# A change to a kernel

A Trainium2 kernel in Tile for eight cores. Each change is traced through the code before it is run; then its result is given, and at the end why.

## The inputs

From the reference program:

~~~python
kernel_name = 'mk_prb_d1_jaxref_r4_728603'
~~~

The reference program's inputs, by name, type and shape, before any split over the cores:

~~~text
L0_attn_x: bfloat16 [16, 1024, 256]
L0_attn_log_A: bfloat16 [256, 32]
L0_attn_B_w: bfloat16 [32, 256]
L0_attn_B_b: bfloat16 [32]
L0_attn_C_w: bfloat16 [32, 256]
L0_attn_C_b: bfloat16 [32]
L0_attn_D_skip: bfloat16 [256]
L0_attn_dt_w: bfloat16 [256, 256]
L0_attn_dt_b: bfloat16 [256]
L0_ffn_wg: bfloat16 [256, 8]
L0_ffn_w1: bfloat16 [8, 256, 1024]
L0_ffn_b1: bfloat16 [8, 1024]
L0_ffn_w2: bfloat16 [8, 1024, 256]
L0_ffn_b2: bfloat16 [8, 256]
~~~

## The kernel

This version passes the check below. Parts that the changes do not touch are left out, as marked.

~~~python
import numpy as np
import concourse.bass as bass
import concourse.tile as tile
from concourse import mybir
from concourse.kernels.custom_comms.mesh import tile_mesh_allgather_device
BF = mybir.dt.bfloat16
F32 = mybir.dt.float32
I32 = mybir.dt.int32
U32 = mybir.dt.uint32
ACTF = mybir.ActivationFunctionType
OP = mybir.AluOpType
AX = mybir.AxisListType
NCORE = 8
S = 1024
D = 256
NST = 32
E = 8
H = 1024
NT = 16
CAP = 4096
NSLOT_T = 39
NG = 4
GN = NST // NG
def input_shard_spec():
    return {"L0_attn_x": (("core_a", "core_b", "hbm"), None, None)}
def kernel(tc: tile.TileContext, ins: dict, outs: list) -> None:
    nc = tc.nc
# ... lines 28 to 34 stand in the diff
    iota8_d = nc.inline_tensor(np.arange(8, dtype=np.float32)[None, :], name="c_iota8")
    iotaj_d = nc.inline_tensor(
        np.repeat(np.arange(40, dtype=np.float32), 8)[None, :], name="c_iotaj"
    )
    before_d = nc.inline_tensor(np.tril(np.ones((8, 8), np.float32), -1), name="c_before")
    from contextlib import ExitStack
    with ExitStack() as stk:
        cst = stk.enter_context(tc.tile_pool(name="cst", bufs=1))
        big = stk.enter_context(tc.tile_pool(name="big", bufs=1))
        tmp = stk.enter_context(tc.tile_pool(name="tmp", bufs=2))
        rep = stk.enter_context(tc.tile_pool(name="rep", bufs=GN + 2))
        lop = stk.enter_context(tc.tile_pool(name="lop", bufs=3))
        ysp = stk.enter_context(tc.tile_pool(name="ysp", bufs=2 * NG + 1))
        ffp = stk.enter_context(tc.tile_pool(name="ffp", bufs=2))
        dr = stk.enter_context(tc.tile_pool(name="dr", bufs=1, space=bass.MemoryType.DRAM))
        psU = stk.enter_context(tc.psum_pool(name="psU", bufs=2))
        psY = stk.enter_context(tc.psum_pool(name="psY", bufs=1))
        psM = stk.enter_context(tc.psum_pool(name="psM", bufs=2))
# ... lines 53 to 67 stand in the diff
        nc.gpsimd.affine_select(
# ... lines 69 to 115 stand in the diff
        bcT = cst.tile([128, 2, 64], BF, name="bcT")
        pt = mtile([128, 2, D], BF)
        for k in range(2):
            for m in range(2):
                nc.tensor.transpose(pt[:, k, m * 128 : (m + 1) * 128], dtw[:, m, k * 128 : (k + 1) * 128], ident[:])
        nc.scalar.copy(wT[:], pt[:])
        pt = mtile([128, 2, 64], BF)
# ... lines 123 to 136 stand in the diff
            for i in range(lo, hi):
                st = tmp.tile([128, nc.vector.BN_STATS_DIM], F32, name="bnst", bufs=8)
                nc.vector.bn_stats(st[:], x_sb[:, i, :])
                sts.append(st)
            for i in range(lo, hi):
                nc.vector.bn_aggr(mv[:, i, :], sts[i - lo][:])
            lv = tmp.tile([128, 8], F32, name="lv")
            nc.scalar.activation(lv[:, 0 : hi - lo], mv[:, lo:hi, 1], ACTF.Ln, bias=eps[:])
            nc.scalar.activation(rstd[:, lo:hi], lv[:, 0 : hi - lo], ACTF.Exp, scale=-0.5)
        def normalise(lo, hi):
            for i in range(lo, hi):
                nc.vector.tensor_scalar(
                    xn[:, i, :], x_sb[:, i, :], mv[:, i, 0:1], rstd[:, i : i + 1], OP.subtract, OP.mult
                )
        def flip(dst, src, lo):
            p = mtile([128, 2, 512], BF)
            for k in range(2):
                for j in range(4):
                    nc.tensor.transpose(
                        p[:, k, j * 128 : (j + 1) * 128], src[:, lo + j, k * 128 : (k + 1) * 128], ident[:]
                    )
            nc.scalar.copy(dst[:, :, lo * 128 : (lo + 4) * 128], p[:])
        dt = big.tile([128, 2, NT * 128], F32, name="dt")
        wTok = big.tile([128, NT, D], BF, name="wTok")
        b_sb = big.tile([128, NT, NST], BF, name="b_sb")
        c_dram = [dr.tile([NST, S], BF, name="c_dram%d" % s) for s in range(2)]
        def proj_b(s, nb):
            pb = mtile([128, 4, NST])
            lo = s * 8 + nb * 4
            for j in range(4):
                for k in range(2):
                    nc.tensor.matmul(
                        pb[:, j, :],
                        lhsT=xnT[:, k, (lo + j) * 128 : (lo + j + 1) * 128],
                        rhs=bcT[:, k, 0:32],
                        start=k == 0,
                        stop=k == 1,
                    )
            nc.vector.tensor_tensor(
# ... lines 176 to 182 stand in the diff
                    nc.tensor.matmul(
                        pc[:],
                        lhsT=bcT[:, k, 32:64],
                        rhs=xnT[:, k, s * 1024 + nb * 512 : s * 1024 + (nb + 1) * 512],
# ... lines 187 to 196 stand in the diff
            for k in range(2):
                nc.tensor.matmul(
                    z[:], lhsT=wT[:, k, hf * 128 : (hf + 1) * 128], rhs=xnT[:, k, cols], start=k == 0, stop=k == 1
                )
            a = tmp.tile([128, 512], F32, name="sp_a")
            r = tmp.tile([128, 512], F32, name="sp_r")
            nc.scalar.activation(a[:], z[:], ACTF.Abs, bias=dtb_f[:, hf : hf + 1])
            if eng is nc.vector:
                nc.vector.tensor_scalar(r[:], z[:], dtb_f[:, hf : hf + 1], 0.0, OP.add, OP.max)
            else:
                nc.scalar.activation(r[:], z[:], ACTF.Relu, bias=dtb_f[:, hf : hf + 1])
            return a, r
        def dt_f(s, hf, nb, eng, a, r):
            cols = slice(s * 1024 + nb * 512, s * 1024 + (nb + 1) * 512)
            nc.scalar.activation(a[:], a[:], ACTF.Exp, scale=-1.0)
            nc.scalar.activation(a[:], a[:], ACTF.Ln, bias=1.0)
            eng.tensor_tensor(dt[:, hf, cols], r[:], a[:], OP.add)
            w = tmp.tile([128, 512], BF, name="w")
            eng.tensor_tensor(w[:], dt[:, hf, cols], xnT[:, hf, cols], OP.mult)
            return w
        def proj_w(s, hf, nb, w):
            p = mtile([128, 4, 128], BF)
            for j in range(4):
                nc.tensor.transpose(p[:, j, :], w[:, j * 128 : (j + 1) * 128], ident[:])
            lo = s * 8 + nb * 4
            nc.scalar.copy(wTok[:, lo : lo + 4, hf * 128 : (hf + 1) * 128], p[:])
        y_parts = {}
        reps = {}
        cost = {"P": 0.0, "D": 0.0}
        def rep_load(s, n):
            nc.sync.dma_start(
                out=reps[s, n][0][:],
                in_=c_dram[s][n : n + 1, :].partition_broadcast(128).rearrange("p o t -> p (o t)"),
            )
        def rep_tiles(s, n, load=True):
            cr = rep.tile([128, 1024], BF, name="cr")
            dg = rep.tile([128, 8, 128], BF, name="dg")
            nc.gpsimd.affine_select(
                out=dg[:],
                in_=b_sb[:, s * 8 : (s + 1) * 8, n : n + 1].to_broadcast([128, 8, 128]),
                pattern=[[0, 8], [1, 128]],
                compare_op=OP.is_equal,
                fill=0.0,
                base=0,
                channel_multiplier=-1,
            )
            cost["P"] += 1.05
            reps[s, n] = cr, dg
# ... lines 245 to 253 left out
        for lo, hi in CUTS:
            units += [(1, NG - 1, hf, (NG - 1) * GN + q, lo, hi) for hf in range(2) for q in range(GN)]
            ends.append(len(units) - 1)
        NU = len(units)
        carry = cst.tile([128, 2 * GN], BF, name="carry")
        y_last = {}
        ab, uu, hh, hcs, ys_ps = {}, {}, {}, {}, {}
        def emit_a(i):
            s, g, hf, n, lo, hi = units[i]
            t = lop.tile([128, 1024], F32, name="ab", tag="abar", bufs=4)
            nc.scalar.activation(
                t[:, 0 : hi - lo], dt[:, hf, s * 1024 + lo : s * 1024 + hi], ACTF.Exp, scale=negA[:, hf, n : n + 1]
            )
            ab[i] = t
# ... lines 268 to 280 left out
        def emit_s(i):
            s, g, hf, n, lo, hi = units[i]
            w = hi - lo
            h = lop.tile([128, 1024], BF, name="h", tag="h", bufs=4)
            c = hf * GN + n % GN
            nc.vector.tensor_tensor_scan(
                h[:, 0:w], ab.pop(i)[:, 0:w], uu.pop(i)[:, 0:w],
                0.0 if lo == 0 else carry[:, c : c + 1], OP.mult, OP.add,
            )
            if hi < 1024:
                nc.vector.tensor_copy(carry[:, c : c + 1], h[:, w - 1 : w])
                cost["D"] += 0.06
            hh[i] = h
            cost["D"] += 0.06 + 2.133 * w / 1024
        def emit_h(i, eng):
            s, g, hf, n, lo, hi = units[i]
            w = hi - lo
            hc = lop.tile([128, 1024], BF, name="hc", tag="hc", bufs=4)
            eng.tensor_tensor(hc[:, 0:w], hh.pop(i)[:, 0:w], reps[s, n][0][:, lo:hi], OP.mult)
            hcs[i] = hc
        def emit_n(i):
            s, g, hf, n, lo, hi = units[i]
            q = n - g * GN
            w = hi - lo
            blocks = [(b, min(b + 512, w)) for b in range(0, w, 512)]
            if q == 0:
                ys_ps[0] = [psY.tile([128, 512], F32, name="y%d" % nb) for nb in range(len(blocks))]
            hc = hcs.pop(i)
            for nb, (b0, b1) in enumerate(blocks):
                nc.tensor.matmul(
                    ys_ps[0][nb][:, 0 : b1 - b0], lhsT=ident[:], rhs=hc[:, b0:b1],
                    start=q == 0, stop=q == GN - 1,
                )
            if q == GN - 1:
                ys = ysp.tile([128, 1024], BF, name="ys")
                for nb, (b0, b1) in enumerate(blocks):
                    nc.scalar.copy(ys[:, b0:b1], ys_ps[0][nb][:, 0 : b1 - b0])
                if w == 1024:
                    y_parts[s, hf, g] = ys
                else:
                    for j in range(lo // 128, hi // 128):
                        y_last[hf, j] = ys[:, j * 128 - lo : (j + 1) * 128 - lo]
        gate = cst.tile([128, NT, 2], F32, name="gate")
        slot = cst.tile([128, NT, 2], I32, name="slot")
        te = cst.tile([1, 40], I32, name="te")
        xd = dr.tile([40 * 128, D], BF, name="xd")
        od = dr.tile([40 * 128, D], BF, name="od")
# ... lines 328 to 338 stand in the diff
                in_=zero[:].unsqueeze(1).to_broadcast([128, 10, 1024]),
            )
            R["xT"] = big.tile([128, 2, NT * 128], BF, name="xT", tag="xT")
        def router_1():
            xT = R["xT"]
            pl = mtile([128, NT + 1, E])
            for j in range(NT):
                for k in range(2):
                    nc.tensor.matmul(
                        pl[:, j, :], lhsT=xT[:, k, j * 128 : (j + 1) * 128], rhs=wg[:, k, :], start=k == 0, stop=k == 1
# ... lines 349 to 354 stand in the diff
            t1 = r_tile("t1", sh)
            nc.vector.tensor_tensor(
                t1[:], mv[:, :, 0:1].to_broadcast(sh), cs[:].unsqueeze(1).to_broadcast(sh), OP.mult
            )
            nc.vector.tensor_tensor(lg[:], pl[:, 0:NT, :], t1[:], OP.subtract)
            nc.vector.tensor_tensor(lg[:], lg[:], rstd[:].unsqueeze(2).to_broadcast(sh), OP.mult)
            r_tile("mx", [128, NT, 8])
            r_tile("ix", [128, NT, 8], U32)
            cost["D"] += 0.9
        def router_2(lo):
            for j in range(lo, lo + 8):
                nc.vector.max(R["mx"][:, j, :], R["lg"][:, j, :])
            for j in range(lo, lo + 8):
                nc.vector.max_index(R["ix"][:, j, :], R["mx"][:, j, :], R["lg"][:, j, :])
            cost["D"] += 1.25
        def router_3():
            mx, ix = R["mx"], R["ix"]
            ed = r_tile("ed", [128, NT])
            nc.vector.tensor_tensor(ed[:], mx[:, :, 1], mx[:, :, 0], OP.subtract)
            nc.scalar.activation(ed[:], ed[:], ACTF.Exp)
            ixf = r_tile("ixf", [128, NT, 2])
            nc.vector.tensor_copy(ixf[:], ix[:, :, 0:2])
            mask = r_tile("mask", sh4, BF)
            for k in range(2):
                nc.vector.tensor_tensor(
# ... lines 380 to 388 stand in the diff
            nc.tensor.matmul(pp[:, 0, :, :].rearrange("p i c -> p (i c)"), lhsT=upper[:], rhs=mflat, start=True, stop=True)
            nc.tensor.matmul(pp[:, 1, :, :].rearrange("p i c -> p (i c)"), lhsT=ones[:], rhs=mflat, start=True, stop=True)
            tot = r_tile("tot", [128, NT, 2 * E])
            pre = r_tile("pre", sh4)
            nc.scalar.copy(tot[:], pp[:, 1, :, :])
# ... lines 394 to 400 stand in the diff
                nc.vector.tensor_copy(nx[:, 0:stp, :], cum[:, 0:stp, :])
                nc.vector.tensor_tensor(nx[:, stp:, :], cum[:, stp:, :], cum[:, : NT - stp, :], OP.add)
                cum = nx
            grand = r_tile("grand", [128, 2, E])
            nc.vector.tensor_copy(grand[:], cum[:, NT - 1, :].rearrange("p (k e) -> p k e", k=2))
            pref = pre[:].rearrange("p i k e -> p i (k e)")
            nc.vector.tensor_tensor(pref, pref, cum[:], OP.add)
            nc.vector.tensor_tensor(pref, pref, tot[:], OP.subtract)
            every = r_tile("every", [128, 8, 2 * E])
            tile_mesh_allgather_device(
                tc, every[:], grand[:].rearrange("p k e -> p (k e)"), "R p f -> S p R f", replica_groups=groups
            )
            cost["D"] += 2.3
        def router_5():
            grand, pre, mask = R["grand"], R["pre"], R["mask"]
            ne = r_tile("ne", [128, E])
            nc.vector.tensor_tensor(ne[:], grand[:, 0, :], grand[:, 1, :], OP.add)
            nc.vector.tensor_scalar(ne[:], ne[:], 127.0, None, OP.add)
            nti = r_tile("nti", [128, E], I32)
            nc.vector.tensor_copy(nti[:], ne[:])
            nc.vector.tensor_single_scalar(nti[:], nti[:], 7, OP.arith_shift_right)
            ntf = r_tile("ntf", [128, E])
            nc.vector.tensor_copy(ntf[:], nti[:])
            one8 = r_tile("one8", [128, E])
            nc.vector.memset(one8[:], 1.0)
            inc = r_tile("inc", [128, E])
            nc.vector.tensor_tensor_scan(inc[:], one8[:], ntf[:], 0.0, OP.mult, OP.add)
            off = r_tile("off", [128, 2, E])
            nc.vector.tensor_tensor(off[:, 0, :], inc[:], ntf[:], OP.subtract)
            nc.vector.tensor_scalar(off[:, 0, :], off[:, 0, :], 128.0, None, OP.mult)
            nc.vector.tensor_tensor(off[:, 1, :], off[:, 0, :], grand[:, 0, :], OP.add)
            t2 = tmp.tile(sh4, F32, name="t2", tag="cum0", bufs=1)
            nc.vector.tensor_tensor(t2[:], pre[:], off[:].unsqueeze(1).to_broadcast(sh4), OP.add)
            nc.vector.tensor_tensor(t2[:], t2[:], mask[:], OP.mult)
# ... lines 435 to 442 stand in the diff
            nc.vector.tensor_copy(te[:], tef[:])
            cost["D"] += 3.0
        scattered = []
        def scatter(j):
            for k in range(2):
                w = nc.gpsimd.indirect_dma_start(
                    out=xd[:, :],
                    out_offset=bass.IndirectOffsetOnAxis(ap=slot[:, j, k : k + 1].bitcast(U32), axis=0),
                    in_=xn[:, j, :],
                    in_offset=None,
                )
                tc.declare_no_dep(w.ins, group="scatter", reason="the slots of two scatters differ")
                tc.add_to_no_dep_group("scatter", w.ins)
                scattered.append(w)
# ... lines 457 to 463 stand in the diff
                gp[:].rearrange("p k e -> p (k e)"), tv[:].rearrange("p r c -> p c r"), axis=AX.X, op=OP.add
            )
            all0 = r_tile("all0", [128, E])
            nc.vector.tensor_reduce(all0[:], every[:, :, 0:E].rearrange("p r e -> p e r"), axis=AX.X, op=OP.add)
            nc.vector.tensor_tensor(gp[:, 1, :], gp[:, 1, :], all0[:], OP.add)
            nc.vector.tensor_tensor(pre[:], pre[:], gp[:].unsqueeze(1).to_broadcast(sh4), OP.add)
            nc.vector.tensor_tensor(pre[:], pre[:], mask[:], OP.mult)
            loc = r_tile("loc", [128, NT, 2])
            nc.vector.tensor_reduce(loc[:], pre[:], axis=AX.X, op=OP.add)
            nc.vector.tensor_scalar(loc[:], loc[:], float(CAP), None, OP.is_lt)
            nc.vector.tensor_tensor(gate[:, :, 0], den[:], loc[:, :, 0], OP.mult)
            nc.vector.tensor_tensor(ed[:], ed[:], den[:], OP.mult)
# ... lines 476 to 518 stand in the diff
                start=True, stop=False, skip_group_check=True,
            )
            for c in range(4):
                for k in range(2):
# ... lines 523 to 536 stand in the diff
                nc.tensor.matmul(p[:], lhsT=hT[:, c, :], rhs=w2s[:, c, :], start=False, stop=c == 7)
            o = ffp.tile([128, D], BF, name="o_sb")
            nc.scalar.copy(o[:], p[:])
            nc.sync.dma_start(out=od[j * 128 : (j + 1) * 128, :], in_=o[:])
        of = {}
# ... lines 542 to 566 stand in the diff
                nc.tensor.matmul(
                    p[:, hf * 128 : (hf + 1) * 128], lhsT=xnT[:, hf, i * 128 : (i + 1) * 128], rhs=diagD[:, hf, :],
                    start=False, stop=False, skip_group_check=True,
                )
            for hf in range(2):
                for g in gs:
                    nc.tensor.matmul(
                        p[:, hf * 128 : (hf + 1) * 128],
                        lhsT=y_parts[s, hf, g][:, j * 128 : (j + 1) * 128],
                        rhs=ident[:],
                        start=False, stop=hf == 1 and g == gs[-1], skip_group_check=True,
                    )
            nc.scalar.copy(of[s][:, j, :], p[:])
        def experts(i, more):
            s, j = divmod(i, 8)
            p = mtile([128, D])
            if more:
                nc.tensor.matmul(p[:], lhsT=ident[:], rhs=of[s][:, j, :], start=True, stop=False, skip_group_check=True)
            for k in range(2):
                go, dgt = gath.pop((i, k))
                nc.tensor.matmul(
                    p[:], lhsT=dgt[:], rhs=go[:], start=k == 0 and not more, stop=k == 1, skip_group_check=True
                )
            nc.scalar.copy(of[s][:, j, :], p[:])
        def total_last(j):
            p = mtile([128, D])
            nc.tensor.matmul(p[:], lhsT=ident[:], rhs=of[1][:, j, :], start=True, stop=False, skip_group_check=True)
            for hf in range(2):
                nc.tensor.matmul(
                    p[:, hf * 128 : (hf + 1) * 128],
                    lhsT=y_last[hf, j],
                    rhs=ident[:],
                    start=False, stop=hf == 1, skip_group_check=True,
                )
            nc.scalar.copy(of[1][:, j, :], p[:])
        def send(s, pr):
            every = ffp.tile([128, NCORE, 2 * D], BF, name="every", tag="w12")
            tile_mesh_allgather_device(
                tc, every[:], of[s][:, 2 * pr : 2 * pr + 2, :].rearrange("p j d -> p (j d)"),
                "R p f -> S p R f", replica_groups=groups,
            )
            o4 = out[:, :, :].rearrange("(r s) (j p) d -> s j p r d", s=2, p=128)
            for q in range(2):
                nc.sync.dma_start(out=o4[s, 2 * pr + q], in_=every[:, :, q * D : (q + 1) * D])
        ET = mybir.EngineType
        todo = {}
# ... lines 613 to 647 stand in the diff
                    ws[hf, nb] = dt_f(1, hf, nb, nc.gpsimd, *dt_z(1, hf, nb, nc.gpsimd))
                    cost["P"] += 2.5
                at(steps, dt1)
                at(steps + 4, lambda hf=hf, nb=nb: proj_w(1, hf, nb, ws.pop((hf, nb))))
                steps += 4
        at(steps + 2, proj_b, 1, 0)
# ... lines 654 to 668 stand in the diff
            at(G0 + j + 3, experts, j, j < 8)
# ... lines 670 to 675 stand in the diff
                at(e + 3, total_last, j)
            for pr in range(lo // 256, hi // 256):
                at(e + 3, send, 1, pr)
        with tc.manual_schedule(engines={ET.PE, ET.Activation, ET.DVE, ET.Pool}):
            V = nc.vector
# ... lines 681 to 686 stand in the diff
            flip(xnT, xn, 4)
            proj_b(0, 0)
            proj_w(0, 0, 0, w00)
            z01 = dt_z(0, 0, 1, V)
            proj_b(0, 1)
            w01 = dt_f(0, 0, 1, V, *z01)
            for n in range(GN):
                rep_tiles(0, n, load=False)
            emit_a(0)
            proj_w(0, 0, 1, w01)
            emit_u(0)
            emit_a(1)
            proj_c(0)
            for n in range(GN):
                rep_load(0, n)
            emit_u(1)
            emit_a(2)
            cost["P"] = 4.0
            cost["D"] = 0.0
            late = []
            lag = []
            for i in range(NU):
                w = (units[i][5] - units[i][4]) / 1024
                emit_s(i)
                for fn in late:
                    fn()
                late = []
                if cost["P"] + 2.08 * w <= cost["D"] + 1.0:
                    emit_h(i, nc.gpsimd)
                    cost["P"] += 0.07 + 2.01 * w
# ... lines 717 to 724 stand in the diff
                    emit_u(i + 2)
                q = i % (2 * GN)
                nxt = i // (2 * GN) + 1
                if nxt < 2 * NG:
                    s2, g2 = divmod(nxt, NG)
                    if 5 <= q < 7:
# ... lines 731 to 737 stand in the diff
            emit_n(NU - 2)
            emit_n(NU - 1)
            for i in sorted(todo):
                for fn, args in todo[i]:
                    fn(*args)
~~~

## The check

Each version is built for the chip and then run in the instruction-level simulator with its race detector on. The run must end, and the outputs must be finite and agree with the reference within bounds. A version can fail by a data race, a semaphore race, a deadlock, NaN or inf, wrong values, a read of memory that it has not written, or a refusal by the build. The simulator fills memory that was never written with NaN and refuses most reads of bytes that still belong to an earlier tile. Tile gives a tile its slot at its first write; tiles of one tag take their slots in the order in which the code first writes them, while other ready work may be reordered; a deadlock over slots is found when the kernel is built. The race detector takes semaphore waits and drains, with what follows from them, as order. Queue order serves between TensorE's matmuls and transposes, except in the row-tile case below; on another engine it does not order a compute instruction's write after an earlier compute instruction's read, whatever the distance. It also counts as data races, when nothing orders them, two engines on one PSUM bank and 32-partition quadrant, reads included; two matmuls from different row tiles of one tiling mode into one bank and quadrant; and two Pool instructions in which different Q7 cores both read or both write the same 16 partitions, the cores being counted from each operand's start partition. A wait on an engine's compute instruction covers its earlier compute instructions. Most reads of SBUF or PSUM bytes last written under another tensor's name are refused, padding included.

## Change 1, to the kernel above

~~~diff
--- before.py
+++ after.py
@@ -28,7 +28,6 @@
     x = ins["L0_attn_x"]
     out = outs[0]
     groups = [list(range(NCORE))]
-    upper_d = nc.inline_tensor(np.triu(np.ones((128, 128), np.float32), 1), name="c_upper")
     sel_d = nc.inline_tensor(
         np.kron(np.eye(8, dtype=np.float32), np.ones((1, 128), np.float32)), name="c_sel"
     )
@@ -53,15 +52,47 @@
         def mtile(shape, dt=F32):
             return psM.tile(shape, dt, name="m", tag="m")
         nc.scalar.preload_act_table_set("natural_log_exp_and_others")
-        x_sb = big.tile([128, NT, D], BF, name="x_sb")
-        for s in range(2):
-            for q in range(2):
-                eng = nc.sync if q == 0 else nc.scalar
-                lo = s * 8 + q * 4
-                eng.dma_start(
-                    out=x_sb[:, lo : lo + 4, :],
-                    in_=x[s, q * 512 : (q + 1) * 512, :].rearrange("(i p) d -> p i d", p=128),
-                )
+        x_sb = big.tile([128, NT, D], BF, name="x_sb", tag="x_sb")
+        def load_x(eng, s, q):
+            lo = s * 8 + q * 4
+            eng.dma_start(
+                out=x_sb[:, lo : lo + 4, :],
+                in_=x[s, q * 512 : (q + 1) * 512, :].rearrange("(i p) d -> p i d", p=128),
+            )
+        load_x(nc.sync, 0, 0)
+        dtw = tmp.tile([128, 2, D], BF, name="dtw", bufs=1)
+        nc.scalar.dma_start(out=dtw[:], in_=ins["L0_attn_dt_w"][:, :].rearrange("(k p) d -> p k d", p=128))
+        load_x(nc.scalar, 0, 1)
+        bcw = tmp.tile([64, D], BF, name="bcw", bufs=1)
+        nc.scalar.dma_start(out=bcw[0:32, :], in_=ins["L0_attn_B_w"][:, :])
+        nc.scalar.dma_start(out=bcw[32:64, :], in_=ins["L0_attn_C_w"][:, :])
+        dtb = cst.tile([128, 2], BF, name="dtb")
+        nc.sync.dma_start(out=dtb[:], in_=ins["L0_attn_dt_b"][:].rearrange("(k p) -> p k", p=128))
+        logA = tmp.tile([128, 2, NST], BF, name="logA", bufs=1)
+        nc.sync.dma_start(out=logA[:], in_=ins["L0_attn_log_A"][:, :].rearrange("(k p) n -> p k n", p=128))
+        bb = cst.tile([128, NST], BF, name="bb")
+        nc.sync.dma_start(
+            out=bb[:],
+            in_=ins["L0_attn_B_b"][:].rearrange("(o n) -> o n", o=1).partition_broadcast(128).rearrange("p o n -> p (o n)"),
+        )
+        cb = cst.tile([32, 1], BF, name="cb")
+        nc.sync.dma_start(out=cb[:], in_=ins["L0_attn_C_b"][:].rearrange("(p o) -> p o", o=1))
+        load_x(nc.sync, 1, 0)
+        load_x(nc.sync, 1, 1)
+        wg = cst.tile([128, 2, E], BF, name="wg")
+        nc.sync.dma_start(out=wg[:], in_=ins["L0_ffn_wg"][:, :].rearrange("(k p) e -> p k e", p=128))
+        dsk = cst.tile([128, 2], BF, name="dsk")
+        nc.sync.dma_start(out=dsk[:], in_=ins["L0_attn_D_skip"][:].rearrange("(k p) -> p k", p=128))
+        iota8 = cst.tile([128, 8], F32, name="iota8")
+        nc.sync.dma_start(out=iota8[:], in_=iota8_d[0:1, :].partition_broadcast(128).rearrange("p o e -> p (o e)"))
+        iotaj = cst.tile([1, 40, 8], BF, name="iotaj")
+        nc.gpsimd.memset(iotaj[:], 0.0)
+        pid = nc.sync.partition_id()
+        before = cst.tile([128, 8], F32, name="before")
+        nc.sync.dma_start(
+            out=before[:],
+            in_=before_d[bass.ds(pid, 1), :].partition_broadcast(128).rearrange("p o e -> p (o e)"),
+        )
         ones = cst.tile([128, 128], BF, name="ones")
         nc.gpsimd.memset(ones[:], 1.0)
         ident = cst.tile([128, 128], BF, name="ident")
@@ -69,47 +100,25 @@
             out=ident[:], in_=ones[:], pattern=[[1, 128]], compare_op=OP.is_equal, fill=0.0, base=0, channel_multiplier=-1
         )
         upper = cst.tile([128, 128], BF, name="upper")
-        nc.gpsimd.dma_start(out=upper[:], in_=upper_d[:, :])
+        nc.gpsimd.affine_select(
+            out=upper[:], in_=ones[:], pattern=[[1, 128]], compare_op=OP.is_gt, fill=0.0, base=0, channel_multiplier=-1
+        )
         sel = cst.tile([128, 1024], BF, name="sel")
-        nc.vector.memset(sel[:], 0.0)
+        nc.gpsimd.memset(sel[:], 0.0)
         nc.gpsimd.dma_start(out=sel[0:8, :], in_=sel_d[:, :])
-        iota8 = cst.tile([128, 8], F32, name="iota8")
-        nc.sync.dma_start(out=iota8[:], in_=iota8_d[0:1, :].partition_broadcast(128).rearrange("p o e -> p (o e)"))
-        iotaj = cst.tile([1, 40, 8], F32, name="iotaj")
-        nc.sync.dma_start(out=iotaj[:], in_=iotaj_d[0:1, :].rearrange("o (j e) -> o j e", e=8))
-        pid = nc.sync.partition_id()
-        before = cst.tile([128, 8], F32, name="before")
-        nc.sync.dma_start(
-            out=before[:],
-            in_=before_d[bass.ds(pid, 1), :].partition_broadcast(128).rearrange("p o e -> p (o e)"),
-        )
-        dtw = tmp.tile([128, 2, D], BF, name="dtw", bufs=1)
-        nc.scalar.dma_start(out=dtw[:], in_=ins["L0_attn_dt_w"][:, :].rearrange("(k p) d -> p k d", p=128))
-        bcw = tmp.tile([64, D], BF, name="bcw", bufs=1)
-        nc.scalar.dma_start(out=bcw[0:32, :], in_=ins["L0_attn_B_w"][:, :])
-        nc.scalar.dma_start(out=bcw[32:64, :], in_=ins["L0_attn_C_w"][:, :])
-        wg = cst.tile([128, 2, E], BF, name="wg")
-        nc.sync.dma_start(out=wg[:], in_=ins["L0_ffn_wg"][:, :].rearrange("(k p) e -> p k e", p=128))
-        dtb = cst.tile([128, 2], BF, name="dtb")
-        nc.sync.dma_start(out=dtb[:], in_=ins["L0_attn_dt_b"][:].rearrange("(k p) -> p k", p=128))
-        dsk = cst.tile([128, 2], BF, name="dsk")
-        nc.sync.dma_start(out=dsk[:], in_=ins["L0_attn_D_skip"][:].rearrange("(k p) -> p k", p=128))
-        cb = cst.tile([32, 1], BF, name="cb")
-        nc.sync.dma_start(out=cb[:], in_=ins["L0_attn_C_b"][:].rearrange("(p o) -> p o", o=1))
-        bb = cst.tile([128, NST], BF, name="bb")
-        nc.sync.dma_start(
-            out=bb[:],
-            in_=ins["L0_attn_B_b"][:].rearrange("(o n) -> o n", o=1).partition_broadcast(128).rearrange("p o n -> p (o n)"),
-        )
-        logA = tmp.tile([128, 2, NST], BF, name="logA", bufs=1)
-        nc.sync.dma_start(out=logA[:], in_=ins["L0_attn_log_A"][:, :].rearrange("(k p) n -> p k n", p=128))
+        nc.gpsimd.dma_start(out=iotaj[:], in_=iotaj_d[0:1, :].rearrange("o (j e) -> o j e", e=8))
         negA = cst.tile([128, 2, NST], F32, name="negA")
-        nc.scalar.activation(negA[:], logA[:], ACTF.Exp)
-        nc.gpsimd.tensor_scalar(negA[:], negA[:], -1.0, None, OP.mult)
         dtb_f = cst.tile([128, 2], F32, name="dtb_f")
         nc.gpsimd.tensor_copy(dtb_f[:], dtb[:])
         cb_f = cst.tile([32, 1], F32, name="cb_f")
-        nc.gpsimd.tensor_copy(cb_f[:], cb[:])
+        dsk_f = cst.tile([128, 2], F32, name="dsk_f")
+        diagD = cst.tile([128, 2, 128], BF, name="diagD")
+        def late_consts():
+            nc.gpsimd.tensor_copy(cb_f[:], cb[:])
+            nc.gpsimd.tensor_scalar(negA[:], negA[:], -1.0, None, OP.mult)
+            nc.gpsimd.tensor_copy(dsk_f[:], dsk[:])
+            for k in range(2):
+                nc.gpsimd.tensor_scalar(diagD[:, k, :], ident[:], dsk_f[:, k : k + 1], None, OP.mult)
         eps = cst.tile([128, 1], F32, name="eps")
         nc.vector.memset(eps[:], 1e-5)
         wT = cst.tile([128, 2, D], BF, name="wT")
@@ -123,14 +132,9 @@
         for k in range(2):
             nc.tensor.transpose(pt[:, k, :], bcw[:, k * 128 : (k + 1) * 128], ident[0:64, 0:64])
         nc.scalar.copy(bcT[:], pt[:])
-        diagD = cst.tile([128, 2, 128], BF, name="diagD")
-        dsk_f = cst.tile([128, 2], F32, name="dsk_f")
-        nc.gpsimd.tensor_copy(dsk_f[:], dsk[:])
-        for k in range(2):
-            nc.gpsimd.tensor_scalar(diagD[:, k, :], ident[:], dsk_f[:, k : k + 1], None, OP.mult)
         mv = cst.tile([128, NT, 2], F32, name="mv")
         rstd = cst.tile([128, NT], F32, name="rstd")
-        xn = big.tile([128, NT, D], BF, name="xn")
+        xn = big.tile([128, NT, D], BF, name="xn", tag="xn")
         xnT = big.tile([128, 2, NT * 128], BF, name="xnT")
         def stats(lo, hi):
             sts = []
@@ -176,7 +180,6 @@
                 b_sb[:, lo : lo + 4, :], pb[:], bb[:].unsqueeze(1).to_broadcast([128, 4, NST]), OP.add
             )
         def proj_c(s):
-            c_sb = tmp.tile([32, 1024], BF, name="c_sb", bufs=1)
             for nb in range(2):
                 pc = mtile([32, 512])
                 for k in range(2):
@@ -187,10 +190,9 @@
                         start=k == 0,
                         stop=k == 1,
                     )
-                nc.scalar.activation(
-                    c_sb[:, nb * 512 : (nb + 1) * 512], pc[:], ACTF.Identity, bias=cb_f[:, 0:1]
-                )
-            nc.sync.dma_start(out=c_dram[s][:, :], in_=c_sb[:])
+                c_sb = tmp.tile([32, 512], BF, name="c_sb", tag="w")
+                nc.scalar.activation(c_sb[:], pc[:], ACTF.Identity, bias=cb_f[:, 0:1])
+                nc.sync.dma_start(out=c_dram[s][:, nb * 512 : (nb + 1) * 512], in_=c_sb[:])
         def dt_z(s, hf, nb, eng):
             cols = slice(s * 1024 + nb * 512, s * 1024 + (nb + 1) * 512)
             z = mtile([128, 512])
@@ -328,11 +330,11 @@
         R = {}
         sh = [128, NT, E]
         sh4 = [128, NT, 2, E]
-        def r_tile(name, shape, dt_=F32):
-            R[name] = tmp.tile(shape, dt_, name="r_" + name, bufs=1)
+        def r_tile(name, shape, dt_=F32, tag=None):
+            R[name] = tmp.tile(shape, dt_, name="r_" + name, tag=tag or "r_" + name, bufs=1)
             return R[name]
         def router_0():
-            zero = ffp.tile([128, 1024], BF, name="zero", tag="hT")
+            zero = ffp.tile([128, 1024], BF, name="zero", tag="hT", bufs=3)
             nc.gpsimd.memset(zero[:], 0.0)
             nc.sync.dma_start(
                 out=xd[:, :].rearrange("(a p b) d -> p a (b d)", p=128, b=4),
@@ -349,6 +351,9 @@
                     )
             for k in range(2):
                 nc.tensor.matmul(pl[:, NT, :], lhsT=ones[:], rhs=wg[:, k, :], start=k == 0, stop=k == 1)
+            R["pl"] = pl
+        def router_1b():
+            pl = R["pl"]
             cs = r_tile("cs", [128, E])
             nc.vector.tensor_copy(cs[:], pl[:, NT, :])
             lg = r_tile("lg", sh)
@@ -380,9 +385,6 @@
                     mask[:, :, k, :], iota8[:].unsqueeze(1).to_broadcast(sh),
                     ixf[:, :, k : k + 1].to_broadcast(sh), OP.is_equal,
                 )
-            den = r_tile("den", [128, NT])
-            nc.vector.tensor_scalar(den[:], ed[:], 1.0, None, OP.add)
-            nc.vector.reciprocal(den[:], den[:])
             pp = mtile([128, 2, NT, 2 * E])
             R["pp"] = pp
             mflat = mask[:].rearrange("p i k e -> p (i k e)")
@@ -394,7 +396,10 @@
             nc.scalar.copy(pre[:].rearrange("p i k e -> p i (k e)"), pp[:, 0, :, :])
             cost["D"] += 1.0
         def router_4():
-            tot, pre = R["tot"], R["pre"]
+            tot, pre, ed = R["tot"], R["pre"], R["ed"]
+            den = r_tile("den", [128, NT])
+            nc.vector.tensor_scalar(den[:], ed[:], 1.0, None, OP.add)
+            nc.vector.reciprocal(den[:], den[:])
             cum = tot
             for lv, stp in enumerate((1, 2, 4, 8)):
                 nx = tmp.tile([128, NT, 2 * E], F32, name="cum%d" % (lv % 2), tag="cum%d" % (lv % 2), bufs=1)
@@ -435,8 +440,10 @@
             slf = r_tile("slf", [128, NT, 2])
             nc.vector.tensor_reduce(slf[:], t2[:], axis=AX.X, op=OP.add)
             nc.vector.tensor_copy(slot[:], slf[:])
-            tge = r_tile("tge", [1, 40, 8])
-            nc.vector.tensor_tensor(tge[:], iotaj[:], inc[0:1, :].unsqueeze(1).to_broadcast([1, 40, 8]), OP.is_ge)
+            incb = r_tile("incb", [1, E], BF)
+            nc.vector.tensor_copy(incb[:], inc[0:1, :])
+            tge = r_tile("tge", [1, 40, 8], BF, tag="r_tot")
+            nc.vector.tensor_tensor(tge[:], iotaj[:], incb[0:1, :].unsqueeze(1).to_broadcast([1, 40, 8]), OP.is_ge)
             tef = r_tile("tef", [1, 40])
             nc.vector.tensor_reduce(tef[:], tge[:], axis=AX.X, op=OP.add)
             nc.vector.tensor_scalar(tef[:], tef[:], 7.0, None, OP.min)
@@ -457,7 +464,7 @@
             cost["P"] += 1.95
         def router_6():
             every, pre, mask, ed, den = (R[k] for k in ("every", "pre", "mask", "ed", "den"))
-            tv = r_tile("tv", [128, 8, 2 * E])
+            tv = r_tile("tv", [128, 8, 2 * E], tag="r_t1")
             nc.vector.tensor_tensor(tv[:], every[:], before[:].unsqueeze(2).to_broadcast([128, 8, 2 * E]), OP.mult)
             gp = r_tile("gp", [128, 2, E])
             nc.vector.tensor_reduce(
@@ -476,43 +483,56 @@
             nc.vector.tensor_tensor(gate[:, :, 1], ed[:], loc[:, :, 1], OP.mult)
             cost["D"] += 1.8
         w1, b1, w2, b2 = (ins["L0_ffn_" + k] for k in ("w1", "b1", "w2", "b2"))
-        bias_t = [cst.tile([128, 128 + D], BF, name="bias%d" % k) for k in range(2)]
+        bias_t = [cst.tile([128, 128 + D], BF, name="bias%d" % k) for k in range(4)]
         for t in bias_t:
-            nc.vector.memset(t[:], 0.0)
+            nc.gpsimd.memset(t[:], 0.0)
         row0 = cst.tile([128, 128], BF, name="row0")
-        nc.vector.memset(row0[:], 0.0)
-        nc.vector.memset(row0[0:1, :], 1.0)
+        nc.gpsimd.memset(row0[:], 0.0)
+        nc.gpsimd.memset(row0[0:1, :], 1.0)
         F = {}
         def ffn_load(j):
             ev = nc.sync.value_load(te[0:1, j : j + 1], min_val=0, max_val=7)
-            w12 = ffp.tile([128, 4096], BF, name="w12", tag="w12")
+            if j % 4 < 2:
+                w12 = ffp.tile([128, 4096], BF, name="w12", tag="w12")
+            else:
+                w12 = big.tile([128, 4096], BF, name="w12", tag="xn" if j % 4 == 2 else "x_sb")
             w1s = w12[:, 0:2048].rearrange("p (k h) -> p k h", k=2)
             w2s = w12[:, 2048:4096].rearrange("p (k d) -> p k d", k=8)
             nc.sync.dma_start(out=w1s, in_=w1[bass.ds(ev, 1), :, :].rearrange("o (k p) h -> p (o k) h", p=128))
             nc.sync.dma_start(out=w2s, in_=w2[bass.ds(ev, 1), :, :].rearrange("o (k p) d -> p (o k) d", p=128))
-            bs = bias_t[j % 2]
+            bs = bias_t[j % 4]
             nc.sync.dma_start(out=bs[0:8, 0:128], in_=b1[bass.ds(ev, 1), :].rearrange("o (k p) -> (o k) p", p=128))
             nc.sync.dma_start(out=bs[0:1, 128:], in_=b2[bass.ds(ev, 1), :])
-            xg = ffp.tile([128, D], BF, name="xg")
-            rd = nc.sync.dma_start(out=xg[:], in_=xd[j * 128 : (j + 1) * 128, :])
+            F[j] = [w1s, w2s, bs]
+        G = {}
+        def ffn_rows(p):
+            n = min(2, NSLOT_T - 2 * p)
+            xg = ffp.tile([128, 2, D], BF, name="xg", bufs=2)
+            rd = nc.sync.dma_start(
+                out=xg[:, 0:n, :], in_=xd[2 * p * 128 : (2 * p + n) * 128, :].rearrange("(a p) d -> p a d", p=128)
+            )
             for w in scattered:
                 tc.add_manual_dep(
                     rd.ins, w.ins.name,
                     mybir.DependencyInfo(mybir.DependencyClass.Sync, mybir.DependencyReason.DATA),
                     reason="rows of the slots",
                 )
-            F[j] = [w1s, w2s, bs, xg]
-        def ffn_flip(j):
-            xg = F[j][3]
-            p = mtile([128, 2, 128], BF)
-            for k in range(2):
-                nc.tensor.transpose(p[:, k, :], xg[:, k * 128 : (k + 1) * 128], ident[:])
-            xgT = ffp.tile([128, 2, 128], BF, name="xgT")
-            nc.scalar.copy(xgT[:], p[:])
-            hT = ffp.tile([128, 8, 128], BF, name="hT")
-            F[j] += [xgT, hT]
+            G[p] = xg
+        def ffn_flip(p):
+            xg = G[p]
+            n = min(2, NSLOT_T - 2 * p)
+            t = mtile([128, 2, 2, 128], BF)
+            for a in range(n):
+                for k in range(2):
+                    nc.tensor.transpose(t[:, a, k, :], xg[:, a, k * 128 : (k + 1) * 128], ident[:])
+            xgT = ffp.tile([128, 2, 2, 128], BF, name="xgT", bufs=2)
+            nc.scalar.copy(xgT[:, 0:n], t[:, 0:n])
+            G[p] = xgT
         def ffn_up(j, q):
-            w1s, w2s, bs, xg, xgT, hT = F[j]
+            if q == 0:
+                F[j].append(ffp.tile([128, 8, 128], BF, name="hT", bufs=3))
+            w1s, w2s, bs, hT = F[j]
+            xgT = G[j // 2]
             p = mtile([128, 4, 128])
             nc.tensor.matmul(
                 p[:].rearrange("p a b -> p (a b)"), lhsT=bs[:, 0:128], rhs=sel[:, q * 512 : (q + 1) * 512],
@@ -523,14 +543,14 @@
                     nc.tensor.matmul(
                         p[:, c, :],
                         lhsT=w1s[:, k, (q * 4 + c) * 128 : (q * 4 + c + 1) * 128],
-                        rhs=xgT[:, k, :],
+                        rhs=xgT[:, j % 2, k, :],
                         start=False,
                         stop=k == 1 and c == 3,
                         skip_group_check=True,
                     )
             nc.scalar.activation(hT[:, q * 4 : (q + 1) * 4, :], p[:], ACTF.Relu)
         def ffn_down(j):
-            w1s, w2s, bs, xg, xgT, hT = F.pop(j)
+            w1s, w2s, bs, hT = F.pop(j)
             p = mtile([128, D])
             nc.tensor.matmul(p[:], lhsT=row0[:], rhs=bs[:, 128:], start=True, stop=False)
             for c in range(8):
@@ -542,25 +562,30 @@
         gath = {}
         def gather(i):
             for k in range(2):
-                go = ffp.tile([128, D], BF, name="go", bufs=6)
+                go = ffp.tile([128, D], BF, name="go", bufs=4)
                 nc.gpsimd.indirect_dma_start(
                     out=go[:],
                     out_offset=None,
                     in_=od[:, :],
                     in_offset=bass.IndirectOffsetOnAxis(ap=slot[:, i, k : k + 1].bitcast(U32), axis=0),
                 )
-                dgt = ffp.tile([128, 128], BF, name="dgt", bufs=6)
+                dgt = ffp.tile([128, 128], BF, name="dgt", bufs=4)
                 nc.scalar.activation(dgt[:], ident[:], ACTF.Copy, scale=gate[:, i, k : k + 1])
                 gath[i, k] = go, dgt
             cost["P"] += 1.95
         def begin():
             both = big.tile([128, 2, 8, D], BF, name="both", tag="xT")
             of[0], of[1] = both[:, 0, :, :], both[:, 1, :, :]
+        xs = {}
+        def load_again(i):
+            s, j = divmod(i, 8)
+            xs[i] = ffp.tile([128, D], BF, name="xs")
+            nc.sync.dma_start(out=xs[i][:], in_=x[s, j * 128 : (j + 1) * 128, :])
         def stem(i, more):
             s, j = divmod(i, 8)
             gs = range(NG) if s == 0 else range(NG - 1)
             p = mtile([128, D])
-            nc.tensor.matmul(p[:], lhsT=ident[:], rhs=x_sb[:, i, :], start=True, stop=False, skip_group_check=True)
+            nc.tensor.matmul(p[:], lhsT=ident[:], rhs=xs.pop(i)[:], start=True, stop=False, skip_group_check=True)
             if more:
                 nc.tensor.matmul(p[:], lhsT=ident[:], rhs=of[s][:, j, :], start=False, stop=False, skip_group_check=True)
             for hf in range(2):
@@ -613,35 +638,40 @@
         def at(i, fn, *args):
             todo.setdefault(i, []).append((fn, args))
         R0 = 6
-        F0 = R0 + 28
+        F0 = R0 + 30
         ws = {}
-        def dt0(nb):
-            ws["h", nb] = dt_f(0, 1, nb, nc.vector, *dt_z(0, 1, nb, nc.vector))
+        def z0(nb):
+            ws["z", nb] = dt_z(0, 1, nb, nc.vector)
+        def f0(nb):
+            ws["h", nb] = dt_f(0, 1, nb, nc.vector, *ws.pop(("z", nb)))
         def w0(nb):
             proj_w(0, 1, nb, ws.pop(("h", nb)))
-        at(0, dt0, 0)
-        at(1, w0, 0)
-        at(1, dt0, 1)
-        at(2, w0, 1)
+        at(0, z0, 0)
+        at(1, f0, 0)
+        at(1, z0, 1)
+        at(2, w0, 0)
+        at(2, f0, 1)
+        at(3, w0, 1)
         at(3, stats, 8, 12)
         at(4, stats, 12, 16)
         at(4, normalise, 8, 12)
         at(5, normalise, 12, 16)
-        at(R0 + 1, flip, xnT, xn, 8)
-        at(R0 + 2, flip, xnT, xn, 12)
         at(R0, router_0)
         for q in range(4):
             at(R0 + 1 + q, lambda q=q: flip(R["xT"], x_sb, q * 4))
         at(R0 + 5, router_1)
-        at(R0 + 6, router_2, 0)
-        at(R0 + 7, router_2, 8)
-        at(R0 + 8, router_3)
-        at(R0 + 9, router_4)
-        at(R0 + 11, router_5)
+        at(R0 + 6, flip, xnT, xn, 8)
+        at(R0 + 6, router_1b)
+        at(R0 + 7, router_2, 0)
+        at(R0 + 8, router_2, 8)
+        at(R0 + 8, flip, xnT, xn, 12)
+        at(R0 + 9, router_3)
+        at(R0 + 10, router_4)
+        at(R0 + 12, router_5)
         for j in range(NT):
-            at(R0 + 12 + (j * 4) // 5, scatter, j)
-        at(R0 + 14, router_6)
-        steps = F0 - 3
+            at(R0 + 13 + (j * 4) // 5, scatter, j)
+        at(R0 + 16, router_6)
+        steps = F0 - 4
         for hf in range(2):
             for nb in range(2):
                 def dt1(hf=hf, nb=nb):
@@ -654,15 +684,18 @@
         at(steps + 3, proj_b, 1, 1)
         at(steps + 3, proj_c, 1)
         for j in range(NSLOT_T):
-            f = F0 + (3 * j) // 2
-            at(f - 2, ffn_load, j)
-            at(f - 1, ffn_flip, j)
-            at(f, ffn_up, j, 0)
-            at(f, ffn_up, j, 1)
-            at(f + 1, ffn_down, j)
-        G0 = F0 + (3 * NSLOT_T) // 2 + 3
+            f = 4 * F0 + 7 * j
+            if j % 2 == 0:
+                at(f // 4 - 4, ffn_rows, j // 2)
+                at(f // 4 - 2, ffn_flip, j // 2)
+            at(f // 4 - 3, ffn_load, j)
+            at(f // 4, ffn_up, j, 0)
+            at((f + 3) // 4, ffn_up, j, 1)
+            at((f + 8) // 4, ffn_down, j)
+        G0 = F0 + (7 * NSLOT_T) // 4 + 3
         at(66, begin)
         for j in range(8):
+            at(65 + j, load_again, j)
             at(67 + j, stem, j, False)
         for j in range(NT):
             at(G0 + j, gather, j)
@@ -670,6 +703,7 @@
         for pr in range(4):
             at(G0 + 8 + 3 * pr, send, 0, pr)
         for j in range(8):
+            at(113 + j, load_again, 8 + j)
             at(115 + j, stem, 8 + j, True)
         for (lo, hi), e in zip(CUTS, ends):
             for j in range(lo // 128, hi // 128):
@@ -681,6 +715,8 @@
             stats(0, 4)
             normalise(0, 4)
             flip(xnT, xn, 0)
+            nc.scalar.activation(negA[:], logA[:], ACTF.Exp)
+            late_consts()
             stats(4, 8)
             normalise(4, 8)
             w00 = dt_f(0, 0, 0, V, *dt_z(0, 0, 0, V))
@@ -717,8 +753,6 @@
                 else:
                     late.append(lambda i=i: emit_h(i, nc.vector))
                     cost["D"] += 0.07 + 0.54 * w
-                if i + 3 < NU:
-                    emit_a(i + 3)
                 if i >= 2:
                     emit_n(i - 2)
                 if i + 2 < NU:
@@ -731,7 +765,12 @@
                         rep_tiles(s2, g2 * GN + q - 5)
                     elif 9 <= q < 15:
                         rep_tiles(s2, g2 * GN + q - 7)
-                for fn, args in todo.pop(i, []):
+                work = todo.pop(i, [])
+                for fn, args in work[:1]:
+                    fn(*args)
+                if i + 3 < NU:
+                    emit_a(i + 3)
+                for fn, args in work[1:]:
                     fn(*args)
             for fn in late:
                 fn()
~~~

### Trace

1. The diff in order.
   - `upper_d` goes; `upper` comes from `affine_select`.
   - Input loads are reordered, `x_sb` and `xn` get tags, and `iotaj` becomes BF by a gpsimd DMA.
   - `late_consts` defers `cb_f`, `negA`, `dsk_f`, `diagD`.
   - `c_sb` shrinks to 512 columns under tag "w".
   - `r_tile` takes a tag: `tge` uses "r_tot", `tv` uses "r_t1".
   - `router_1` is split, and `den` moves to `router_4`.
   - The FFN uses four weight buffers (two "w12", "xn", "x_sb"), four bias tiles, paired rows, and `hT` with 3 buffers.
   - `go` and `dgt` drop to 4 buffers. `stem` reads a reloaded `xs`.
   - The schedule moves: `F0`, `G0`, expert spacing, `emit_a` after the first work item.

2. Constants. Is `upper` the same matrix? The expression is column minus partition, kept where `is_gt` 0, so strictly above the diagonal, as `np.triu(..., 1)`. `iotaj` casts F32 to BF on the gpsimd queue, which the Trainium skill's DMA page names as the queue for casts; 0 to 39 are exact in BF. `negA` is written by the Exp before `late_consts()` negates it, and `emit_a(0)` comes later. `cb_f` is written there before `proj_c(0)`. Closed.

3. `c_sb` under tag "w" (2 slots): order w00, w01, two `c_sb`. `proj_w(0,0,0)` and `proj_w(0,0,1)` both precede `proj_c(0)`, so the slots free. In the loop, `f0(0)` is at 1, `w0(0)` at 2 before `f0(1)`. `proj_c(1)` falls at 48+3 = 51, after the last `proj_w` at 48. No cycle there.

4. Router tags. `tot` is last read in `router_4` by the subtraction into `pref`; `tge` is written in `router_5`. `t1` is last read in `router_1b`; `tv` comes in `router_6`. `pl` stays open from step 11 to step 12 while `flip(xnT, xn, 8)` takes the other `m` slot; two slots suffice and the flip's copy does not need `pl` released. Good.

5. Weights in `xn` and `x_sb`. Sizes: 16·256·2 = 8192 bytes, and 4096·2 = 8192. Last readers of `x_sb` are the `xT` flips at steps 7 to 10, because `stem` now reads `xs`. Last readers of `xn` are the scatters, at 19 + 60//5 = 31. `F0` = 36, so `ffn_load(2)` is at 158//4 − 3 = 36 and `ffn_load(3)` at 165//4 − 3 = 38. Each slot is requested after its last reader was traced.

6. Expert rotation. Slot 0: `ffn_down(0)` at 152//4 = 38, `ffn_load(4)` at 172//4 − 3 = 40. Middle, j=20: f = 284, down at 73, and `ffn_load(24)` at 312//4 − 3 = 75. Last, j=38: f = 410, down at 418//4 = 104. `hT` with three slots covers `up(j+1)` before `down(j)`. Row pairs: rows at 32, flip at 34, next rows at 158//4 − 4 = 35; two `xg` slots hold. The last pair has n = 1 and only `xgT[:, 0:1]` is written; j=38 reads `j % 2` = 0. This holds.

7. `go`/`dgt` with 4 slots: do gathers deadlock? `G0` = 36 + 273//4 + 3 = 36 + 68 + 3 = 107. `gather(2)` at 109 needs the slots of `experts(0)`, at 110. On ACT, `dgt(2)` waits for TensorE matmuls of `experts(0)`. Those need `go(0)`, `dgt(0)`, `of[0]` and one `m` slot, all produced earlier in ACT and Pool order; the `emit_n(107)` and `emit_n(108)` ahead on TensorE need products whose Exp and Pool steps were issued by step 108, or DVE work that is not blocked. At 115, `stem(8)` holds one `m` slot until an ACT copy behind `dgt(8)`, but `experts(6)` at 116 takes the slot of `experts(5)`, copied ahead of `dgt(8)`. No cycle appears.

8. `xs` with two slots: `load_again` at 65 and 66, then at 67 `stem(0)` was appended (j=0) before `load_again(2)` (j=2). The second run at 113 to 122 follows the same pattern. The reloads fetch `x[s, j*128:(j+1)*128]`, the rows that `x_sb[:, i, :]` held. Closed.

9. With `G0` = 107, who writes `of[1]` before `stem` of s=1 reads it? The call is `at(115 + j, stem, 8 + j, True)`, and `more` makes it read `rhs=of[s][:, j, :]`. The writer meant to come first is `at(G0 + j + 3, experts, j, j < 8)`, whose `experts` for i ≥ 8 has `more` False and starts fresh with `start=k == 0 and not more`.
   - Formerly `F0` = 34 and `G0` = 34 + 117//2 + 3 = 95: `experts(8)` at 106, `experts(15)` at 113, all before 115.
   - Now `experts(8)` is at 107 + 11 = 118 and `experts(15)` at 125.
   - First trip: `stem(8)` at 115 reads `of[1][:, 0, :]`, written at 118. Middle: `stem(12)` at 119, writer at 122. Last: `stem(15)` at 122, writer at 125. Every trip is three steps early.

10. Could other code have filled these bytes? `begin` at 66 makes `both` with tag "xT"; its stems at 67 to 74 and `experts(0)` to `experts(7)` write only `both[:, 0]`. `of[1]` is written by `stem`, `experts(i ≥ 8)` and `total_last`, none before the read in `stem(8)`. The region last held `xT`, written by the router flips under another name. Dependencies follow traced order, so the TensorE read in `stem(8)` has no producer to wait for; the later `experts(8)` copy becomes a write after it. The manual TensorE schedule also keeps stem ahead of experts.

11. Were it tolerated, values would also be lost: `experts(8)` overwrites `of[1][:, 0, :]` with the expert sum alone, dropping the stem. That is a later symptom of the same inversion.

12. Weighing. The slot rotations, tag reuses and Pool constants close. The inversion of `stem(8..15)` and `experts(8..15)` is certain on every schedule: the matmul at step 115 reads bytes of `both` never written under its name, still belonging to `xT`. The wrong sums would come only afterwards. The forecast is a refused read of another tile's data.

Verdict before the run: it reads memory that it has not written, or goes out of bounds (chance of passing: 4 in 100).

### Result

The version read memory that it had not written, or went out of bounds.

~~~text
concourse.bass_interp.WorkerFailure: Worker process crashed during simulation: 1 (exit code 1), 2 (exit code 1), 3 (exit code 1), 4 (exit code 1), 5 (exit code 1), 6 (exit code 1), 7 (exit code 1), 8 (exit code 1)
Worker 1 raised RuntimeError: Attempt to read data for sbuf tensor both_3216 (id: 496) accessed memory that's potentially conflicting with
- xT_603 (line 343, id: 124)
(The other workers' errors are in this exception's `raised`, and on stderr.)
~~~

## Trying a fix

Step 9 found this fault. The refused read of `both_3216` (id 496) is `stem(8)` taking `of[1]`; the conflict, `xT_603` (line 343, id 124), is the earlier holder of tag "xT". Whichever of `stem` and `experts` comes first must start the sum, so the `more` flags must follow the new order.

~~~diff
--- before.py
+++ after.py
@@ -700,10 +700,10 @@
         for j in range(NT):
             at(G0 + j, gather, j)
-            at(G0 + j + 3, experts, j, j < 8)
+            at(G0 + j + 3, experts, j, True)
         for pr in range(4):
             at(G0 + 8 + 3 * pr, send, 0, pr)
         for j in range(8):
             at(113 + j, load_again, 8 + j)
-            at(115 + j, stem, 8 + j, True)
+            at(115 + j, stem, 8 + j, False)
         for (lo, hi), e in zip(CUTS, ends):
             for j in range(lo // 128, hi // 128):
~~~

For each row of s=1 `stem` now starts the sum at 115 + j and `experts` adds to it at 118 + j, as for s=0. The first `total_last` likely falls at 130, after `experts(15)` at 125. Both helpers still write one `m` tile and copy it once, so no slot rotation moves, and `of` is rounded to BF equally often. The risk left is a fault in the gathers, sends or races that the stopped run had not reached. Chance of passing: 86 in 100.

The patched version passed the check.

The run confirms the cure: with the two `more` flags swapped, the check passes, on the simulator and not on a chip. The patch cures the fault. It keeps every step number and gives up no part of the change; `experts` for s=1 now depends on the copy of `stem`. Moving `load_again` and `stem` to `117 + j` and `119 + j` would be another place to mend. That the first `total_last` falls at 130 leans on the left-out lines that fill `units` before the loop over `CUTS`.

## Why change 1 failed

The deciding rule is the check's: most reads of bytes last written under another tile's name are refused, and the matmul's read in `stem(8)` is one of them. The order of two calls comes from the steps given to `at`, and only one of those was tied to `G0`. Before the change the base was low enough that every `experts` of s=1 had written its row of `of[1]` when its `stem` read it.

By the code a chip would be harmed too (not run): stem would add stale `xT` data, then `experts(8)` with `more` False would overwrite it, losing the stem.

The trace in hindsight. The forecast was right. Step 9 decided it, with step 10 naming the `xT` bytes. Step 7 leaned on left-out `emit_u` lines; that the run reached the simulator shows that the build found no slot deadlock with four `go` and `dgt` buffers, and the patched version keeps those buffers and passes. Step 10's place for `total_last` leaned on the left-out lines that fill `units` before the loop over `CUTS`. Step 11's second fault, the overwritten stem, is absent from the patched version, where `more` is True for every `experts` call.

To carry over. When a change moves one derived schedule base such as `G0`, recompute the steps of calls pinned to literals such as `115 + j`, and check that whichever call starts an accumulator (`more` False) still comes before the call that reads it.
